# A change to a kernel

A Trainium2 kernel in raw Bass. Each change is traced through the code before it is run; then its result is given, and at the end why.

## The inputs

From the reference program:

~~~python
kernel_name = 'mk_conv_seq_d4_conv_nchw512_r4_b485a4'
~~~

The reference program's inputs, by name, type and shape:

~~~text
x: float32 [2, 128, 16, 16]
L0_conv_gamma: float32 [128]
L0_conv_beta: float32 [128]
L0_conv_wq: float32 [128, 128]
L0_conv_bq: float32 [128]
L0_conv_wk: float32 [128, 128]
L0_conv_bk: float32 [128]
L0_conv_wv: float32 [128, 128]
L0_conv_bv: float32 [128]
L0_conv_wp: float32 [128, 128]
L0_conv_bp: float32 [128]
L1_conv_Wq: float32 [16, 128]
L1_conv_bq: float32 [16]
L1_conv_Wk: float32 [16, 128]
L1_conv_bk: float32 [16]
L1_conv_Wv: float32 [128, 128]
L1_conv_bv: float32 [128]
L1_conv_gamma_pam: float32 [1]
L1_conv_gamma_cam: float32 [1]
L2_conv_Wq: float32 [192, 128]
L2_conv_Wk: float32 [192, 128]
L2_conv_Wv: float32 [128, 128]
L2_conv_Wout: float32 [128, 128]
L2_conv_bout: float32 [128]
L3_conv_norm_g: float32 [128, 1, 1]
L3_conv_q_w: float32 [128, 128]
L3_conv_q_dw: float32 [128, 1, 3, 3]
L3_conv_k_w: float32 [128, 128]
L3_conv_k_dw: float32 [128, 1, 3, 3]
L3_conv_v_w: float32 [128, 128]
L3_conv_v_dw: float32 [128, 1, 3, 3]
L3_conv_out_w: float32 [128, 128]
L3_conv_out_norm_g: float32 [128, 1, 1]
L3_conv_ff_g1: float32 [128, 1, 1]
L3_conv_ff_w1: float32 [256, 128]
L3_conv_ff_g2: float32 [256, 1, 1]
L3_conv_ff_w2: float32 [128, 256]
~~~

## The kernel

This version passes the check below. Parts that the changes do not touch are left out, as marked.

~~~python
import concourse.bass as bass
from concourse import mybir
from contextlib import ExitStack
NB = 2
C = 128
H = W = 16
N = H * W
NT = N // 128
CQ = C // 8
HEADS, D = 8, 16
QUAD = 32
HG = C // QUAD
NG = HEADS // HG
EMB = 64
HID = 2 * C
TAPS = 9
GN_GROUP = 4
EPS_GN, EPS_LN = 1e-6, 1e-5
PACK_A = [("gmean", C),
          ("gamma", 1), ("beta", 1), ("bq0", 1), ("bk0", 1), ("bv0", 1), ("bp0", 1),
          ("bq1", 1), ("bk1", 1), ("bv1", 1), ("gpam", 1), ("gcam", 1), ("bout", 1),
          ("norm_g", 1), ("out_norm_g", 1), ("ff_g1", 1), ("ff_g2", 2),
          ("wqT0", C), ("wkT0", C), ("wv0", C), ("wpT0", C), ("ident", C)]
FIRST_A = PACK_A[:-5]
PACK_B = [("wqT1", C), ("wkT1", C), ("wvT1", C),
          ("wqx", C), ("wkx", C), ("wqe", C), ("wke", C), ("emb", N), ("headcol", HEADS),
          ("wvx", NG * C), ("wout", C)]
PACK_C = [("w1x1T", 3 * C), ("cmean", C), ("headmask", C), ("outwT", C), ("w1T", HID), ("w2T", HID), ("kdw", TAPS)]
def places(pack):
    at, out = 0, {}
    for name, width in pack:
        out[name] = (at, at + width)
        at += width
    return out, at
def build(nc, x, pack_a, pack_b, pack_c, taps, out):
    fp32 = mybir.dt.float32
    ALU = mybir.AluOpType
    ACT = mybir.ActivationFunctionType
    AX = mybir.AxisListType
    with ExitStack() as ctx:
        def sb(name, shape):
            return ctx.enter_context(nc.sbuf_tensor(name, shape, fp32))
        def sem(name):
            return ctx.enter_context(nc.semaphore(name))
        at_a, width_a = places(PACK_A)
        at_b, width_b = places(PACK_B)
        at_c, width_c = places(PACK_C)
        wa, wb, wc = sb("wa", [128, width_a]), sb("wb", [128, width_b]), sb("wc", [128, width_c])
        def A(name):
            return wa[:, at_a[name][0]:at_a[name][1]]
        def B(name):
            return wb[:, at_b[name][0]:at_b[name][1]]
        def K(name):
            return wc[:, at_c[name][0]:at_c[name][1]]
        ident = A("ident")
        tapw = sb("tapw", [128, TAPS * 2 * C])
        convw = sb("convw", [128, TAPS, 2, C])
        wg = sb("wg", [128, 3 * C])
        wpvT = sb("wpvT", [128, C])
        bias0 = sb("bias0", [128, 1])
        gbv = sb("gbv", [128, 1])
        outwc = sb("outwc", [128, C])
        outws = sb("outws", [128, 2])
        w1c = sb("w1c", [128, HID])
        w1g = sb("w1g", [128, HID])
        w2c = sb("w2c", [128, 2, C])
        w2g = sb("w2g", [128, 2, C])
        warm = ctx.enter_context(nc.sbuf_tensor("warm", [128, 512], mybir.dt.bfloat16))
        mhalf = sb("mhalf", [128, 4])
        def per_batch(name, shape):
            return [sb(f"{name}_{b}", shape) for b in range(NB)]
        x0 = per_batch("x0", [128, N])
        st0 = per_batch("st0", [128, 6])
        mv0 = per_batch("mv0", [128, 2])
        gs0 = per_batch("gs0", [128, 2])
        sm0 = per_batch("sm0", [128, 8])
        hn0 = per_batch("hn0", [128, N])
        xb0 = per_batch("xb0", [128, N])
        q0, k0 = per_batch("q0", [128, N]), per_batch("k0", [128, N])
        v0 = per_batch("v0", [128, NT, C])
        nmax = per_batch("nmax", [128, 2 * NT])
        psum_ = per_batch("sums", [128, 2 * NT])
        rsum = per_batch("rsum", [128, 2 * NT])
        p0, pT0 = per_batch("p0", [128, NT, N]), per_batch("pT0", [128, NT, N])
        rb0, t0, x1 = per_batch("rb0", [128, N]), per_batch("t0", [128, N]), per_batch("x1", [128, N])
        xb1 = per_batch("xb1", [128, N])
        q1, k1 = per_batch("q1", [128, N]), per_batch("k1", [128, N])
        v1 = per_batch("v1", [128, NT, C])
        p1, pT1 = per_batch("p1", [128, NT, N]), per_batch("pT1", [128, NT, N])
        rb1, t1, pam = per_batch("rb1", [128, N]), per_batch("t1", [128, N]), per_batch("pam", [128, N])
        pamT = per_batch("pamT", [128, NT, C])
        cmin, csum, cscale = per_batch("cmin", [128, 1]), per_batch("csum", [128, 1]), per_batch("cscale", [128, 2])
        ce, ceT = per_batch("ce", [128, C]), per_batch("ceT", [128, C])
        x2, xb2 = per_batch("x2", [128, N]), per_batch("xb2", [128, N])
        q2, k2 = per_batch("q2", [128, N]), per_batch("k2", [128, N])
        qh2 = per_batch("qh2", [128, HEADS, N])
        v2 = per_batch("v2", [128, NT, NG * C])
        nmax2 = per_batch("nmax2", [128, HEADS, NT])
        sum2, rsum2 = per_batch("sum2", [128, NT, HEADS]), per_batch("rsum2", [128, NT, HEADS])
        rsx2 = per_batch("rsx2", [128, NT, HEADS, D])
        S2_BANKS, T2_BANKS, P2_RING, PT2_RING = 2, 2, 3, 2 * HG
        p2 = [sb(f"p2_{i}", [128, NT, N]) for i in range(P2_RING)]
        pT2 = [sb(f"pT2_{i}", [128, NT, N]) for i in range(PT2_RING)]
        rb2, o2 = per_batch("rb2", [128, N]), per_batch("o2", [128, N])
        x3, xc3 = per_batch("x3", [128, N]), per_batch("xc3", [128, N])
        st3 = per_batch("st3", [128, 4, NT, 6])
        mv3 = per_batch("mv3", [128, 4, NT, 2])
        ve3 = per_batch("ve3", [128, 4, NT])
        rs3 = per_batch("rs3", [128, 4, NT])
        fsh = [per_batch(f"fsh{dx}", [128, H + 2, W]) for dx in range(3)]
        k1x1 = per_batch("k1x1", [128, H, W])
        kacc = per_batch("kacc", [128, 2, H, W])
        kc = per_batch("kc", [128, N])
        nmk, sumk, rsk = per_batch("nmk", [128, 1]), per_batch("sumk", [128, 1]), per_batch("rsk", [128, 2])
        ek, ekT = per_batch("ek", [128, N]), per_batch("ekT", [128, NT, C])
        v3 = per_batch("v3", [128, NT, C])
        mq, sq, rq = (per_batch(n, [128, NT, HEADS]) for n in ("mq", "sq", "rq"))
        qs, eq, qn = (per_batch(n, [128, NT, HEADS, D]) for n in ("qs", "eq", "qn"))
        qT, cm = per_batch("qT", [128, N]), per_batch("cm", [128, C])
        th, s3 = per_batch("th", [128, N]), per_batch("s3", [128, N])
        ycg, x4a, x4 = per_batch("ycg", [128, N]), per_batch("x4a", [128, N]), per_batch("x4", [128, N])
        h3, hT3 = per_batch("h3", [128, NT, HID]), per_batch("hT3", [128, 2, N])
        rb4, fo, y = per_batch("rb4", [128, N]), per_batch("fo", [128, N]), per_batch("y", [128, N])
        bank = [ctx.enter_context(nc.psum_tensor(f"bank{i}", [128, 512], fp32)) for i in range(8)]
        def tiles(t, n=NT):
            return t[:, :].rearrange("p (t c) -> p t c", t=n)
        LA, LB, LC, LD = (bank[6], bank[4]), (bank[3], bank[7]), (bank[2], bank[0]), (bank[5], bank[1])
        STEPS = NB * HEADS
        def head_of(u):
            b, n = divmod(u, HEADS)
            g, i = divmod(n, HG)
            return b, NG * i + g
        NAMES = """a2_in warm_set vec a_in x_in b_in c_in tap_in zeroed mhalf_set wg_done conv_w wpv_p wpv_w bias0_w gbv_w outw_c w1g_w w1c_w
            w2g_w w2m_p w2c_w gin0_d g0_p ve0_d rstd0_d hn0_d q0_p k0_p v0_p q0_d k0_d v0_d s0_p max0_d e0_d
            rs0_d t0_p pT0_d rb0_p rb0_d pv0_p x1_d q1_p k1_p v1_p q1_d k1_d v1_d s1_p max1_d e1_d rsg1_d t1_p
            pT1_d rb1_p rb1_d pv1_p pam_d pamT_p pamT_d cen_p min_d ce_d ceT_p ceT_d co_p x2_d q2_p k2_p v2_p
            q2_d k2_d v2_d s2_p e2_d t2_p pT2e_d pT2o_d pv2_p rs2_d qh2_d rsx2_d f0_d f2_d rb2_p rb2_d o2_d w2_p
            x3_d x3T_p ve3_d rs3_d mean3_p xc3_d rb3_p f_d k3m_d ek_d ekT_p ekT_d v3_d qs_d eq_d qn_d qT_p qT_d
            ctx_p cm_d o3_p th_d s3_d yc_p yT_p ycg_d ve4_d rs4_d rb4_p x4_d x4T_p ve5_d rs5_d h_p h_d ve6_d
            rs6_d rb6_p rb6_d hT_p hT_d ff_p y_d stored max2_d k1x1_p k1x1_d v3_p q3_p""".split()
        s = {n: sem(n) for n in NAMES}
        block = ctx.enter_context(nc.Block())
        @block.sync
        def _(sp):
            sp.dma_start(x0[0][:, :], x[0].rearrange("c h w -> c (h w)")).then_inc(s["x_in"], 16)
            first = at_a[FIRST_A[-1][0]][1]
            sp.dma_start(wa[:, 0:first], pack_a[:, 0:first]).then_inc(s["a_in"], 16)
            sp.dma_start(wa[:, first:width_a], pack_a[:, first:width_a]).then_inc(s["a2_in"], 16)
            sp.dma_start(wb[:, :], pack_b).then_inc(s["b_in"], 16)
            sp.dma_start(wc[:, :], pack_c).then_inc(s["c_in"], 16)
            for b in range(NB):
                sp.wait_ge(s["y_d"], b + 1)
                sp.dma_start(out[b].rearrange("c h w -> c (h w)"), y[b][:, :]).then_inc(s["stored"], 16)
            sp.wait_ge(s["stored"], 16 * NB)
        @block.gpsimd
        def _(pool):
            nc.gpsimd.memset(mhalf[:, :], -0.5).then_inc(s["mhalf_set"], 1)
            for b in range(NB):
                for dx in range(3):
                    nc.gpsimd.memset(fsh[dx][b][:, :, :], 0.0).then_inc(s["zeroed"], 1)
            pool.wait_ge(s["mhalf_set"], 1)
            def inverse_root(dst, src, ready, done, b, width):
                pool.wait_ge(ready, b + 1)
                nc.gpsimd.tensor_tensor(dst, src, mhalf[:, 0:width], ALU.pow).then_inc(done, 1)
            for b in range(NB):
                inverse_root(sm0[b][:, 2:3], sm0[b][:, 1:2], s["ve0_d"], s["rstd0_d"], b, 1)
            pool.wait_ge(s["wg_done"], 1)
            pool.wait_ge(s["tap_in"], 16)
            for t in range(TAPS):
                nc.gpsimd.tensor_tensor(convw[:, t, :, :].rearrange("p a o -> p (a o)"), wg[:, C:3 * C],
                                        tapw[:, t * 2 * C:(t + 1) * 2 * C], ALU.mult).then_inc(s["conv_w"], 1)
            for u in range(NB * HEADS):
                b, h = head_of(u)
                pool.wait_ge(s["q2_d"], b + 1)
                nc.gpsimd.tensor_scalar(qh2[b][:, h, :], q2[b][:, :], B("headcol")[:, h:h + 1], 1.0,
                                        ALU.mult, ALU.mult).then_inc(s["qh2_d"], 1)
            for b in range(NB):
                nc.gpsimd.memset(kacc[b][:, 1, :, :], 0.0).then_inc(s["zeroed"], 1)
            def rs2_widen(b):
                pool.wait_ge(s["rs2_d"], b + 1)
                nc.gpsimd.tensor_copy(rsx2[b][:, :, :, :], rsum2[b][:, :, :].unsqueeze(3).broadcast_to([128, NT, HEADS, D])).then_inc(s["rsx2_d"], 1)
            def root(n, ready, done):
                return lambda b: inverse_root(rs3[b][:, n, :], ve3[b][:, n, :], ready, done, b, NT)
            root3, root4 = root(0, s["ve3_d"], s["rs3_d"]), root(1, s["ve4_d"], s["rs4_d"])
            root5, root6 = root(2, s["ve5_d"], s["rs5_d"]), root(3, s["ve6_d"], s["rs6_d"])
            def shift_right_edge(b):
                pool.wait_ge(s["f_d"], b + 1)
                nc.gpsimd.tensor_copy(fsh[2][b][:, 1:H + 1, 0:W - 1], fsh[1][b][:, 1:H + 1, 1:W]).then_inc(s["f2_d"], 1)
            for stage, b in ((rs2_widen, 0), (root3, 0), (shift_right_edge, 0), (rs2_widen, 1), (root3, 1), (shift_right_edge, 1),
                             (root4, 0), (root5, 0), (root4, 1), (root6, 0), (root5, 1), (root6, 1)):
                stage(b)
        @block.scalar
        def _(act):
            act.dma_start(x0[1][:, :], x[1].rearrange("c h w -> c (h w)")).then_inc(s["x_in"], 16)
            act.dma_start(tapw[:, :], taps.partition_broadcast(128)).then_inc(s["tap_in"], 16)
            def exps(b, src, dst, nm, sums, max_d, e_d):
                act.wait_ge(max_d, b + 1)
                for t in range(NT):
                    nc.scalar.activation(dst[b][:, t, :], tiles(src)[:, t, :], ACT.Exp, bias=nm[:, t:t + 1],
                                         accum_out=sums[:, t:t + 1]).then_inc(e_d, 1)
            for b in range(NB):
                act.wait_ge(s["k0_p"], b + 1)
                nc.scalar.activation(k0[b][:, :], bank[4 * b + 1][:, 0:N], ACT.Identity, bias=A("bk0")).then_inc(s["k0_d"], 1)
                act.wait_ge(s["v0_p"], b + 1)
                nc.scalar.activation(v0[b][:, :, :], tiles(bank[4 * b + 2], 4)[:, 0:NT, :], ACT.Copy).then_inc(s["v0_d"], 1)
            for b in range(NB):
                exps(b, bank[4 * b + 3], p0, nmax[b][:, 0:NT], psum_[b][:, 0:NT], s["max0_d"], s["e0_d"])
            for b in range(NB):
                act.wait_ge(s["rb0_p"], b + 1)
                nc.scalar.activation(rb0[b][:, :], bank[4 * b + 1][:, 0:N], ACT.Copy).then_inc(s["rb0_d"], 1)
            for b in range(NB):
                act.wait_ge(s["k1_p"], b + 1)
                nc.scalar.activation(k1[b][:, :], bank[4 * b + 1][:, 0:N], ACT.Identity, bias=A("bk1")).then_inc(s["k1_d"], 1)
                act.wait_ge(s["v1_p"], b + 1)
                nc.scalar.activation(v1[b][:, :, :], tiles(bank[4 * b + 3], 4)[:, 0:NT, :], ACT.Copy).then_inc(s["v1_d"], 1)
            for b in range(NB):
                exps(b, bank[4 * b + 2], p1, nmax[b][:, NT:2 * NT], psum_[b][:, NT:2 * NT], s["max1_d"], s["e1_d"])
            for b in range(NB):
                act.wait_ge(s["rb1_p"], b + 1)
                nc.scalar.activation(rb1[b][:, :], bank[4 * b + 1][:, 0:N], ACT.Copy).then_inc(s["rb1_d"], 1)
            for b in range(NB):
                act.wait_ge(s["min_d"], b + 1)
                nc.scalar.activation(ce[b][:, :], bank[4 * b + 1][:, 0:C], ACT.Exp, bias=cmin[b][:, :], scale=-1.0,
                                     accum_out=csum[b][:, :]).then_inc(s["ce_d"], 1)
            for b in range(NB):
                act.wait_ge(s["k2_p"], b + 1)
                nc.scalar.activation(k2[b][:, :], bank[4 * b + 1][:, 0:N], ACT.Copy).then_inc(s["k2_d"], 1)
                act.wait_ge(s["v2_p"], b + 1)
                nc.scalar.activation(v2[b][:, :, :], tiles(bank[4 * b + 2]), ACT.Copy).then_inc(s["v2_d"], 1)
            def head_exps(u):
                b, h = head_of(u)
                act.wait_ge(s["max2_d"], u + 1)
                if u >= P2_RING:
                    act.wait_ge(s["t2_p"], u - P2_RING + 1)
                for t in range(NT):
                    nc.scalar.activation(p2[u % P2_RING][:, t, :], tiles(bank[u % S2_BANKS])[:, t, :], ACT.Exp,
                                         bias=nmax2[b][:, h, t:t + 1], accum_out=sum2[b][:, t, h:h + 1]).then_inc(s["e2_d"], 1)
            def head_evac(u):
                act.wait_ge(s["t2_p"], u + 1)
                if u >= PT2_RING:
                    act.wait_ge(s["pv2_p"], (u - PT2_RING) // HG + 1)
                nc.scalar.activation(pT2[u % PT2_RING][:, :, :], tiles(bank[4 + u % T2_BANKS]), ACT.Copy).then_inc(s["pT2o_d"], 1)
            def rb2_evac(b):
                act.wait_ge(s["rb2_p"], b + 1)
                nc.scalar.activation(rb2[b][:, :], LA[b][:, 0:N], ACT.Copy).then_inc(s["rb2_d"], 1)
            def shift_left_edge(b):
                act.wait_ge(s["f_d"], b + 1)
                act.wait_ge(s["zeroed"], 3 * NB)
                nc.scalar.activation(fsh[0][b][:, 1:H + 1, 1:W], fsh[1][b][:, 1:H + 1, 0:W - 1], ACT.Copy).then_inc(s["f0_d"], 1)
            def k1x1_evac(b):
                act.wait_ge(s["k1x1_p"], b + 1)
                nc.scalar.activation(k1x1[b][:, :, :].rearrange("p h w -> p (h w)"), LB[b][:, 0:N], ACT.Copy).then_inc(s["k1x1_d"], 1)
            def q_exp(b):
                act.wait_ge(s["qs_d"], b + 1)
                nc.scalar.activation(eq[b][:, :, :, :], qs[b][:, :, :, :], ACT.Exp).then_inc(s["eq_d"], 1)
            def k_exp(b):
                act.wait_ge(s["k3m_d"], b + 1)
                nc.scalar.activation(ek[b][:, :], kc[b][:, :], ACT.Exp, bias=nmk[b][:, :],
                                     accum_out=sumk[b][:, :]).then_inc(s["ek_d"], 1)
            def ekT_evac(b):
                act.wait_ge(s["ekT_p"], b + 1)
                nc.scalar.activation(ekT[b][:, :, :], tiles(LB[b], 4)[:, 0:NT, :], ACT.Copy).then_inc(s["ekT_d"], 1)
            def v3_evac(b):
                act.wait_ge(s["v3_p"], b + 1)
                nc.scalar.activation(v3[b][:, :, :], tiles(LD[b], 4)[:, 0:NT, :], ACT.Copy).then_inc(s["v3_d"], 1)
            def qT_evac(b):
                act.wait_ge(s["qT_p"], b + 1)
                nc.scalar.activation(qT[b][:, :], LB[b][:, 0:N], ACT.Copy).then_inc(s["qT_d"], 1)
            def o3_tanh(b):
                act.wait_ge(s["o3_p"], b + 1)
                nc.scalar.activation(th[b][:, :], LA[b][:, 0:N], ACT.Tanh, scale=0.5).then_inc(s["th_d"], 1)
            def yc_evac(b):
                act.wait_ge(s["yc_p"], b + 1)
                nc.scalar.activation(ycg[b][:, :], LC[b][:, 0:N], ACT.Copy, scale=A("out_norm_g")).then_inc(s["ycg_d"], 1)
            def gelu(b):
                act.wait_ge(s["rs5_d"], b + 1)
                act.wait_ge(s["h_p"], b + 1)
                for t in range(NT):
                    nc.scalar.activation(h3[b][:, t, :], tiles(LD[b])[:, t, :], ACT.Gelu,
                                         scale=rs3[b][:, 2, t:t + 1]).then_inc(s["h_d"], 1)
            def hT_evac(b):
                act.wait_ge(s["hT_p"], b + 1)
                nc.scalar.activation(hT3[b][:, :, :], tiles(LC[b]), ACT.Copy).then_inc(s["hT_d"], 1)
            def rb6_evac(b):
                act.wait_ge(s["rb6_p"], b + 1)
                nc.scalar.activation(rb4[b][:, :], LB[b][:, 0:N], ACT.Copy).then_inc(s["rb6_d"], 1)
            between = {11: rb2_evac, 15: shift_left_edge, 16: k1x1_evac}
            for u in range(STEPS + 2):
                if u < STEPS:
                    head_exps(u)
                if u >= 2 and u % 2:
                    head_evac(u - 2)
                if u in between:
                    between[u](0)
            for stage, b in ((rb2_evac, 1), (q_exp, 0), (k_exp, 0), (v3_evac, 0), (ekT_evac, 0), (shift_left_edge, 1), (k1x1_evac, 1),
                             (qT_evac, 0), (o3_tanh, 0), (q_exp, 1), (k_exp, 1), (yc_evac, 0),
                             (ekT_evac, 1), (v3_evac, 1), (qT_evac, 1), (o3_tanh, 1), (gelu, 0), (yc_evac, 1),
                             (hT_evac, 0), (rb6_evac, 0), (gelu, 1), (hT_evac, 1), (rb6_evac, 1)):
                stage(b)
        @block.vector
        def _(dve):
            counts = {}
            def vec_done(name):
                counts.setdefault(name, []).append(sum(len(c) for c in counts.values()) + 1)
            def vec_at(name, nth):
                return counts[name][nth - 1]
            def vec_last(name):
                return counts[name][-1]
            def norm_stats(b, n, src, ready, ve_d, count):
                dve.wait_ge(ready, count)
                for t in range(NT):
                    nc.vector.bn_stats(st3[b][:, n, t, :], src(t)).then_inc(s["vec"], 1)
                    vec_done("st")
                dve.wait_ge(s["vec"], vec_last("st"))
                for t in range(NT):
                    nc.vector.bn_aggr(mv3[b][:, n, t, :], st3[b][:, n, t, :]).then_inc(s["vec"], 1)
                    vec_done("mv")
                dve.wait_ge(s["vec"], vec_last("mv"))
                nc.vector.tensor_scalar_add(ve3[b][:, n, :], mv3[b][:, n, :, 1], EPS_LN).then_inc(ve_d, 1)
            def row_max(b, scores, ready, nm, max_d):
                dve.wait_ge(ready, b + 1)
                nc.vector.tensor_reduce(nm, tiles(scores), AX.X, ALU.max, negate=True).then_inc(max_d, 1)
            nc.vector.memset(warm[:, :], 0.0).then_inc(s["warm_set"], 1)
            for b in range(NB):
                dve.wait_ge(s["x_in"], 32)
# ... lines 326 to 376 left out
            for b in range(NB):
                dve.wait_ge(s["e0_d"], NT * (b + 1))
                nc.vector.reciprocal(rsum[b][:, 0:NT], psum_[b][:, 0:NT]).then_inc(s["rs0_d"], 1)
                dve.wait_ge(s["t0_p"], b + 1)
                nc.vector.tensor_copy(pT0[b][:, :, :], tiles(bank[4 * b])).then_inc(s["pT0_d"], 1)
            nc.vector.tensor_mul(gbv[:, :], A("gpam"), A("bv1")).then_inc(s["gbv_w"], 1)
            for b in range(NB):
# ... lines 384 to 401 left out
            for j in range(2):
                nc.vector.tensor_scalar_mul(w2g[:, j, :], tiles(K("w2T"))[:, j, :], A("ff_g2")[:, j:j + 1]).then_inc(s["w2g_w"], 1)
            for b in range(NB):
                dve.wait_ge(s["e1_d"], NT * (b + 1))
# ... lines 406 to 409 left out
                dve.wait_ge(s["t1_p"], b + 1)
                nc.vector.tensor_copy(pT1[b][:, :, :], tiles(bank[4 * b])).then_inc(s["pT1_d"], 1)
            for b in range(NB):
                dve.wait_ge(s["pv1_p"], b + 1)
# ... lines 414 to 419 left out
            for b in range(NB):
                dve.wait_ge(s["pamT_p"], b + 1)
                nc.vector.tensor_copy(pamT[b][:, :, :], tiles(bank[4 * b], 4)[:, 0:NT, :]).then_inc(s["pamT_d"], 1)
            for b in range(NB):
                dve.wait_ge(s["cen_p"], b + 1)
                nc.vector.tensor_reduce(cmin[b][:, :], bank[4 * b + 1][:, 0:C], AX.X, ALU.min).then_inc(s["min_d"], 1)
            for b in range(NB):
                dve.wait_ge(s["ceT_p"], b + 1)
# ... lines 428 to 438 left out
            for b in range(NB):
                dve.wait_ge(s["q2_p"], b + 1)
                nc.vector.tensor_scalar(q2[b][:, :], bank[4 * b][:, 0:N], D ** -0.5, None, ALU.mult).then_inc(s["q2_d"], 1)
            for b in range(NB):
                dve.wait_ge(s["x2_d"], b + 1)
# ... lines 444 to 460 left out
            def head_max(u):
                b, h = head_of(u)
                dve.wait_ge(s["s2_p"], u + 1)
                nc.vector.tensor_reduce(nmax2[b][:, h, :], tiles(bank[u % S2_BANKS]), AX.X, ALU.max, negate=True).then_inc(s["max2_d"], 1)
            def head_evac(u):
                dve.wait_ge(s["t2_p"], u + 1)
                if u >= PT2_RING:
                    dve.wait_ge(s["pv2_p"], (u - PT2_RING) // HG + 1)
                nc.vector.tensor_copy(pT2[u % PT2_RING][:, :, :], tiles(bank[4 + u % T2_BANKS])).then_inc(s["pT2e_d"], 1)
            def head_sums(b):
                dve.wait_ge(s["e2_d"], NT * HEADS * (b + 1))
                nc.vector.reciprocal(rsum2[b][:, :, :], sum2[b][:, :, :]).then_inc(s["rs2_d"], 1)
            def o2_norm(b):
                dve.wait_ge(s["rb2_d"], b + 1)
                dve.wait_ge(s["pv2_p"], NG * (b + 1))
                nc.vector.tensor_mul(o2[b][:, :], bank[4 * b + 3][:, 0:N], rb2[b][:, :]).then_inc(s["o2_d"], 1)
            def x3_sum(b):
                dve.wait_ge(s["w2_p"], b + 1)
                dve.wait_ge(s["vec"], vec_at("xb2", b + 1))
                nc.vector.tensor_add(x3[b][:, :], LC[b][:, 0:N], xb2[b][:, :]).then_inc(s["x3_d"], 1)
            def x3_stats(b):
                norm_stats(b, 0, lambda t: tiles(LA[b], 4)[:, t, :], s["x3T_p"], s["ve3_d"], b + 1)
                dve.wait_ge(s["mean3_p"], b + 1)
                nc.vector.tensor_sub(xc3[b][:, :], x3[b][:, :], LB[b][:, 0:N]).then_inc(s["xc3_d"], 1)
            def f_norm(b):
                dve.wait_ge(s["rb3_p"], b + 1)
                dve.wait_ge(s["xc3_d"], b + 1)
                dve.wait_ge(s["zeroed"], 3 * (b + 1))
                nc.vector.tensor_mul(fsh[1][b][:, 1:H + 1, :], xc3[b][:, :].rearrange("p (h w) -> p h w", h=H),
                                     LC[b][:, 0:N].rearrange("p (h w) -> p h w", h=H)).then_inc(s["f_d"], 1)
            def k_taps(b):
                dve.wait_ge(s["k1x1_d"], b + 1)
                order = [(0, 0), (0, -1)] + [(dy, dx) for dy in (-1, 0, 1) for dx in (-1, 0, 1) if (dy, dx) not in ((0, 0), (0, -1))]
                for n, (dy, dx) in enumerate(order):
                    tap = K("kdw")[:, 3 * (dy + 1) + dx + 1:3 * (dy + 1) + dx + 2]
                    oy, ox = slice(max(0, -dy), H - max(0, dy)), slice(max(0, -dx), W - max(0, dx))
                    iy, ix = slice(max(0, dy), H + min(0, dy)), slice(max(0, dx), W + min(0, dx))
                    if n == 1:
                        dve.wait_ge(s["zeroed"], 3 * NB + b + 1)
                    if n >= 2:
                        dve.wait_ge(s["vec"], vec_at("ktap", TAPS * b + n - 1))
                    if n == 0:
                        nc.vector.tensor_scalar_mul(kacc[b][:, 0, :, :], k1x1[b][:, :, :], tap).then_inc(s["vec"], 1)
                    else:
                        acc = kacc[b][:, n % 2, oy, ox]
                        nc.vector.scalar_tensor_tensor(acc, k1x1[b][:, iy, ix], tap, acc, ALU.mult, ALU.add).then_inc(s["vec"], 1)
# ... lines 507 to 513 left out
            def heads(t, b):
                return t[b][:, :, :].unsqueeze(3).broadcast_to([128, NT, HEADS, D])
            def q_max(b):
                dve.wait_ge(s["q3_p"], b + 1)
                q = tiles(LA[b], 4)[:, 0:NT, :].rearrange("p t (h d) -> p t h d", h=HEADS)
                nc.vector.tensor_reduce(mq[b][:, :, :], q, AX.X, ALU.max).then_inc(s["vec"], 1)
                vec_done("mq")
                dve.wait_ge(s["vec"], vec_at("mq", b + 1))
                nc.vector.tensor_tensor(qs[b][:, :, :, :], q, heads(mq, b), ALU.subtract).then_inc(s["qs_d"], 1)
            def q_norm(b):
                dve.wait_ge(s["eq_d"], b + 1)
                nc.vector.reduce_sum(sq[b][:, :, :], eq[b][:, :, :, :], AX.X).then_inc(s["vec"], 1)
                vec_done("sq")
                dve.wait_ge(s["vec"], vec_at("sq", b + 1))
                nc.vector.reciprocal(rq[b][:, :, :], sq[b][:, :, :]).then_inc(s["vec"], 1)
                vec_done("rq")
                dve.wait_ge(s["vec"], vec_at("rq", b + 1))
                nc.vector.tensor_tensor(qn[b][:, :, :, :], eq[b][:, :, :, :], heads(rq, b), ALU.mult).then_inc(s["qn_d"], 1)
            def k_sums(b):
                dve.wait_ge(s["ek_d"], b + 1)
                nc.vector.reciprocal(rsk[b][:, 0:1], sumk[b][:, :]).then_inc(s["vec"], 1)
                vec_done("rkr")
                dve.wait_ge(s["vec"], vec_at("rkr", b + 1))
                nc.vector.tensor_scalar(rsk[b][:, 1:2], rsk[b][:, 0:1], D ** -0.5, None, ALU.mult).then_inc(s["vec"], 1)
                vec_done("rk")
            def context(b):
                dve.wait_ge(s["ctx_p"], b + 1)
                dve.wait_ge(s["vec"], vec_at("rk", b + 1))
                nc.vector.scalar_tensor_tensor(cm[b][:, :], LC[b][:, 0:C], rsk[b][:, 1:2], K("headmask"),
                                               ALU.mult, ALU.mult).then_inc(s["cm_d"], 1)
            def silu(b):
                dve.wait_ge(s["th_d"], b + 1)
                nc.vector.scalar_tensor_tensor(s3[b][:, :], th[b][:, :], 1.0, LA[b][:, 0:N],
                                               ALU.add, ALU.mult).then_inc(s["s3_d"], 1)
            def y_stats(b):
                norm_stats(b, 1, lambda t: tiles(LD[b], 4)[:, t, :], s["yT_p"], s["ve4_d"], b + 1)
            def x4_sum(b):
                dve.wait_ge(s["rb4_p"], b + 1)
                dve.wait_ge(s["ycg_d"], b + 1)
                nc.vector.tensor_mul(x4a[b][:, :], LB[b][:, 0:N], ycg[b][:, :]).then_inc(s["vec"], 1)
                vec_done("x4a")
                dve.wait_ge(s["vec"], vec_at("x4a", b + 1))
                nc.vector.tensor_add(x4[b][:, :], x4a[b][:, :], x3[b][:, :]).then_inc(s["x4_d"], 1)
            def x4_stats(b):
                norm_stats(b, 2, lambda t: tiles(LA[b], 4)[:, t, :], s["x4T_p"], s["ve5_d"], b + 1)
            def h_stats(b):
                norm_stats(b, 3, lambda t: h3[b][:, t, :], s["h_d"], s["ve6_d"], NT * (b + 1))
            def y_sum(b):
                dve.wait_ge(s["ff_p"], b + 1)
                dve.wait_ge(s["rb6_d"], b + 1)
                nc.vector.tensor_mul(fo[b][:, :], LA[b][:, 0:N], rb4[b][:, :]).then_inc(s["vec"], 1)
                vec_done("fo")
                dve.wait_ge(s["vec"], vec_at("fo", b + 1))
                nc.vector.tensor_add(y[b][:, :], fo[b][:, :], x4[b][:, :]).then_inc(s["y_d"], 1)
            between = {8: head_sums, 11: o2_norm, 12: x3_sum, 13: x3_stats, 15: f_norm}
            for u in range(STEPS + 2):
                if u < STEPS:
                    head_max(u)
                if u >= 2 and u % 2 == 0:
                    head_evac(u - 2)
                if u in between:
                    between[u](0)
            for stage, b in ((head_sums, 1), (k_taps, 0), (o2_norm, 1), (q_max, 0), (x3_sum, 1), (x3_stats, 1), (q_norm, 0), (f_norm, 1),
                             (k_sums, 0), (context, 0), (k_taps, 1), (silu, 0), (q_max, 1), (q_norm, 1),
                             (y_stats, 0), (k_sums, 1), (x4_sum, 0), (context, 1), (x4_stats, 0), (silu, 1), (h_stats, 0), (y_stats, 1),
                             (x4_sum, 1), (x4_stats, 1), (y_sum, 0), (h_stats, 1), (y_sum, 1)):
                stage(b)
        @block.tensor
        def _(pe):
            def spread(dst, rows, width=128):
                return nc.tensor.matmul(dst, rows, ident, start=True, stop=True)
            def transposes(dst, src, done):
                for i in range(NT):
                    for t in range(NT):
                        last = nc.tensor.transpose(tiles(dst)[:, i, t * 128:(t + 1) * 128],
                                                   src[:, t, i * 128:(i + 1) * 128], ident)
                last.then_inc(done, 1)
            def keep_clock(n, dst):
                for _ in range(n):
                    nc.tensor.matmul(dst[:, :], warm[:, 0:128], warm[:, :], start=True, stop=True)
            pe.wait_ge(s["warm_set"], 1)
            keep_clock(10, bank[7])
# ... lines 596 to 612 left out
            for b in range(NB):
# ... lines 614 to 616 left out
                for t in range(NT):
                    last = nc.tensor.matmul(tiles(bank[4 * b + 3])[:, t, :], q0[b][:, t * 128:(t + 1) * 128], k0[b][:, :],
                                            start=True, stop=True)
                last.then_inc(s["s0_p"], 1)
            def weigh(b, p, e_d, t_p, rs, rs_d, rb_p):
                pe.wait_ge(e_d, NT * (b + 1))
                transposes(bank[4 * b], p[b], t_p)
                pe.wait_ge(rs_d, b + 1)
                for t in range(NT):
                    last = spread(bank[4 * b + 1][:, t * 128:(t + 1) * 128], rs[:, t:t + 1].broadcast_to([128, 128]))
                last.then_inc(rb_p, 1)
            def mix(b, dst, v, pT, v_d, pT_d, done):
                pe.wait_ge(v_d, b + 1)
                pe.wait_ge(pT_d, b + 1)
                for i in range(NT):
                    last = nc.tensor.matmul(dst, v[b][:, i, :], pT[b][:, i, :], start=(i == 0), stop=(i == NT - 1))
                last.then_inc(done, 1)
            for b in range(NB):
                weigh(b, p0, s["e0_d"], s["t0_p"], rsum[b][:, 0:NT], s["rs0_d"], s["rb0_p"])
            for b in range(NB):
                mix(b, bank[4 * b + 2][:, 0:N], v0, pT0, s["v0_d"], s["pT0_d"], s["pv0_p"])
            pe.wait_ge(s["b_in"], 16)
            for b in range(NB):
# ... lines 640 to 646 left out
            for b in range(NB):
                pe.wait_ge(s["q1_d"], b + 1)
                pe.wait_ge(s["k1_d"], b + 1)
                for t in range(NT):
                    last = nc.tensor.matmul(tiles(bank[4 * b + 2])[:, t, :], q1[b][:, t * 128:(t + 1) * 128], k1[b][:, :],
                                            start=True, stop=True)
                last.then_inc(s["s1_p"], 1)
            for b in range(NB):
                weigh(b, p1, s["e1_d"], s["t1_p"], rsum[b][:, NT:2 * NT], s["rsg1_d"], s["rb1_p"])
            for b in range(NB):
                mix(b, bank[4 * b + 3][:, 0:N], v1, pT1, s["v1_d"], s["pT1_d"], s["pv1_p"])
            for b in range(NB):
                pe.wait_ge(s["pam_d"], b + 1)
# ... lines 660 to 677 left out
            for b in range(NB):
                pe.wait_ge(s["x2_d"], b + 1)
                for n, (wx, done) in enumerate((("wqx", s["q2_p"]), ("wkx", s["k2_p"]))):
                    nc.tensor.matmul(bank[4 * b + n][:, 0:N], B(wx), x2[b][:, :], start=False, stop=True).then_inc(done, 1)
                for t in range(NT):
                    last = nc.tensor.matmul(tiles(bank[4 * b + 2])[:, t, :], x2[b][:, t * 128:(t + 1) * 128], B("wvx"),
                                            start=True, stop=True)
                last.then_inc(s["v2_p"], 1)
            pe.wait_ge(s["c_in"], 16)
            pe.wait_ge(s["w1g_w"], 1)
            pe.wait_ge(s["w2g_w"], 2)
            nc.tensor.matmul(bank[3][:, 0:HID], K("cmean"), w1g[:, :], start=True, stop=True)
            for j in range(2):
                last = nc.tensor.matmul(bank[3][:, HID:HID + C], K("cmean"), w2g[:, j, :], start=(j == 0), stop=(j == 1))
            last.then_inc(s["w2m_p"], 1)
            pe.wait_ge(s["q2_d"], NB)
            pe.wait_ge(s["k2_d"], NB)
            def head_scores(u):
                b, h = head_of(u)
                if u >= S2_BANKS:
                    pe.wait_ge(s["e2_d"], NT * (u - S2_BANKS + 1))
                pe.wait_ge(s["qh2_d"], u + 1)
                for t in range(NT):
                    last = nc.tensor.matmul(tiles(bank[u % S2_BANKS])[:, t, :], qh2[b][:, h, t * 128:(t + 1) * 128], k2[b][:, :],
                                            start=True, stop=True)
                last.then_inc(s["s2_p"], 1)
            def head_transposes(u):
                pe.wait_ge(s["e2_d"], NT * (u + 1))
                if u >= T2_BANKS:
                    pe.wait_ge(s["pT2e_d"] if u % 2 == 0 else s["pT2o_d"], (u - T2_BANKS) // 2 + 1)
                transposes(bank[4 + u % T2_BANKS], p2[u % P2_RING], s["t2_p"])
            def group_mix(grp):
                b, g = divmod(grp, NG)
                pe.wait_ge(s["pT2e_d"], 2 * (grp + 1))
                pe.wait_ge(s["pT2o_d"], 2 * (grp + 1))
                pe.wait_ge(s["v2_d"], b + 1)
                pe.wait_ge(s["w2c_w"], 2)
                for kt in range(NT):
                    for i in range(HG):
                        last = nc.tensor.matmul(bank[4 * b + 3][QUAD * i:QUAD * (i + 1), 0:N],
                                                v2[b][:, kt, g * C + QUAD * i:g * C + QUAD * (i + 1)],
                                                pT2[(grp * HG + i) % PT2_RING][:, kt, :], start=(g == 0 and kt == 0),
                                                stop=(g == NG - 1 and kt == NT - 1), tile_position=(0, QUAD * i), skip_group_check=True)
                last.then_inc(s["pv2_p"], 1)
            def column_spread(dst, rows, done):
                for t in range(NT):
                    last = spread(dst[:, t * 128:(t + 1) * 128], rows(t))
                last.then_inc(done, 1)
            def rb2_spread(b):
                pe.wait_ge(s["rsx2_d"], b + 1)
                pe.wait_ge(s["v2_d"], NB)
                column_spread(LA[b], lambda t: rsx2[b][:, t, :, :].rearrange("p h d -> p (h d)"), s["rb2_p"])
            def w2_out(b):
                pe.wait_ge(s["o2_d"], b + 1)
                nc.tensor.matmul(LC[b][:, 0:N], B("wout"), o2[b][:, :], start=True, stop=True).then_inc(s["w2_p"], 1)
            def x3_transposes(b):
                pe.wait_ge(s["x3_d"], b + 1)
                for t in range(NT):
                    last = nc.tensor.transpose(LA[b][:, t * C:(t + 1) * C], x3[b][:, t * 128:(t + 1) * 128], ident)
                last.then_inc(s["x3T_p"], 1)
                nc.tensor.matmul(LB[b][:, 0:N], K("cmean"), x3[b][:, :], start=True, stop=True).then_inc(s["mean3_p"], 1)
            def rb3_spread(b):
                pe.wait_ge(s["rs3_d"], b + 1)
                column_spread(LC[b], lambda t: rs3[b][:, 0, t:t + 1].broadcast_to([128, 128]), s["rb3_p"])
            def k_1x1(b):
                pe.wait_ge(s["f_d"], b + 1)
                nc.tensor.matmul(LB[b][:, 0:N], wg[:, 0:C], fsh[1][b][:, 1:H + 1, :].rearrange("p h w -> p (h w)"),
                                 start=True, stop=True).then_inc(s["k1x1_p"], 1)
            def conv(dst, b, j, which, done):
                pe.wait_ge(s["conv_w"], TAPS)
                for n, (dx, dy) in enumerate((dx, dy) for dx in (1, 0, 2) for dy in range(3)):
                    if dx == 0 and dy == 0:
                        pe.wait_ge(s["f0_d"], b + 1)
                    if dx == 2 and dy == 0:
                        pe.wait_ge(s["f2_d"], b + 1)
                    row = dy + j * (H // NT)
                    last = nc.tensor.matmul(dst[:, j * C:(j + 1) * C], fsh[dx][b][:, row:row + H // NT, :].rearrange("p h w -> p (h w)"),
                                            convw[:, 3 * dy + dx, which, :], start=(n == 0), stop=(n == TAPS - 1))
                if j == NT - 1:
                    last.then_inc(done, 1)
            def conv_q0(b):
                conv(LA[b], b, 0, 0, s["q3_p"])
            def conv_q1(b):
                conv(LA[b], b, 1, 0, s["q3_p"])
            def conv_v0(b):
                if b == 0:
                    pe.wait_ge(s["pT2o_d"], STEPS // 2)
                conv(LD[b], b, 0, 1, s["v3_p"])
            def conv_v1(b):
                conv(LD[b], b, 1, 1, s["v3_p"])
            def ek_transposes(b):
                pe.wait_ge(s["ek_d"], b + 1)
                for t in range(NT):
                    last = nc.tensor.transpose(LB[b][:, t * C:(t + 1) * C], ek[b][:, t * 128:(t + 1) * 128], ident)
                last.then_inc(s["ekT_p"], 1)
            def ctx_product(b):
                pe.wait_ge(s["ekT_d"], b + 1)
                pe.wait_ge(s["v3_d"], b + 1)
                for t in range(NT):
                    last = nc.tensor.matmul(LC[b][:, 0:C], ekT[b][:, t, :], v3[b][:, t, :], start=(t == 0), stop=(t == NT - 1))
                last.then_inc(s["ctx_p"], 1)
            def q_transposes(b):
                pe.wait_ge(s["qn_d"], b + 1)
                pe.wait_ge(s["ekT_d"], b + 1)
                for t in range(NT):
                    last = nc.tensor.transpose(LB[b][:, t * 128:(t + 1) * 128],
                                               qn[b][:, t, :, :].rearrange("p h d -> p (h d)"), ident)
                last.then_inc(s["qT_p"], 1)
            def o3_product(b):
                pe.wait_ge(s["cm_d"], b + 1)
                pe.wait_ge(s["qT_d"], b + 1)
                nc.tensor.matmul(LA[b][:, 0:N], cm[b][:, :], qT[b][:, :], start=True, stop=True).then_inc(s["o3_p"], 1)
            def y_products(b):
                pe.wait_ge(s["outw_c"], 1)
                pe.wait_ge(s["s3_d"], b + 1)
                for t in range(NT):
                    last = nc.tensor.matmul(LD[b][:, t * C:(t + 1) * C], s3[b][:, t * 128:(t + 1) * 128], outwc[:, :],
                                            start=True, stop=True)
                last.then_inc(s["yT_p"], 1)
                nc.tensor.matmul(LC[b][:, 0:N], outwc[:, :], s3[b][:, :], start=True, stop=True).then_inc(s["yc_p"], 1)
            def rb4_spread(b):
                pe.wait_ge(s["rs4_d"], b + 1)
                column_spread(LB[b], lambda t: rs3[b][:, 1, t:t + 1].broadcast_to([128, 128]), s["rb4_p"])
            def h_products(b):
                pe.wait_ge(s["x4_d"], b + 1)
                pe.wait_ge(s["w1c_w"], 1)
                for t in range(NT):
                    last = nc.tensor.transpose(LA[b][:, t * C:(t + 1) * C], x4[b][:, t * 128:(t + 1) * 128], ident)
                last.then_inc(s["x4T_p"], 1)
                for t in range(NT):
                    last = nc.tensor.matmul(tiles(LD[b])[:, t, :], x4[b][:, t * 128:(t + 1) * 128], w1c[:, :], start=True, stop=True)
                last.then_inc(s["h_p"], 1)
            def h_transposes(b):
                pe.wait_ge(s["h_d"], NT * (b + 1))
                transposes(LC[b], h3[b], s["hT_p"])
            def ff_product(b):
                pe.wait_ge(s["hT_d"], b + 1)
                for j in range(2):
                    last = nc.tensor.matmul(LA[b][:, 0:N], w2c[:, j, :], hT3[b][:, j, :], start=(j == 0), stop=(j == 1))
                last.then_inc(s["ff_p"], 1)
            def rb6_spread(b):
                pe.wait_ge(s["rs6_d"], b + 1)
                column_spread(LB[b], lambda t: rs3[b][:, 3, t:t + 1].broadcast_to([128, 128]), s["rb6_p"])
            between = {10: rb2_spread, 12: w2_out, 13: x3_transposes, 14: rb3_spread, 15: k_1x1, 16: conv_q0, 17: conv_q1}
# ... lines 822 to 855 left out
    def pad(w):
        return np.concatenate([w, np.zeros((w.shape[0], C - w.shape[1]), f)], axis=1)
    def head_groups(w):
        o = np.zeros((w.shape[0], NG, HG, NG, D), f)
        for n in range(NG):
            o[:, n, :, n, :] = w.reshape(-1, HG, NG, D)[:, :, n, :]
        return o.reshape(-1, NG * C)
# ... lines 863 to 882 left out
    def pack(names):
        at, width = places(names)
        o = np.zeros((128, width), f)
        for name, (lo, hi) in at.items():
            a = cols[name].reshape(cols[name].shape[0], hi - lo)
            o[:a.shape[0], lo:hi] = a
        return o
# ... lines 890 to 892 left out
def kernel(**inputs):
# ... lines 894 to 899 left out
    for name, a in _layout(inputs).items():
        a = _np.ascontiguousarray(a)
        arrays[f"in_{name}"] = a
        args.append(nc.dram_tensor(f"in_{name}", a.shape, _mybir.dt.from_np(a.dtype), kind="ExternalInput").ap())
    args.append(nc.dram_tensor("out_0", (NB, C, H, W), _mybir.dt.float32, kind="ExternalOutput").ap())
# ... lines 905 to 907 left out
~~~

## The check

Each version is built for the chip and then run in the instruction-level simulator with its race detector on. The run must end, and the outputs must be finite and agree with the reference within bounds. A version can fail by a data race, a semaphore race, a deadlock, NaN or inf, wrong values, a read of memory that it has not written, or a refusal by the build. The simulator fills memory that was never written with NaN and refuses most reads of bytes that still belong to an earlier tile. The race detector takes semaphore waits and drains, with what follows from them, as order. Queue order serves between TensorE's matmuls and transposes, except in the row-tile case below; on another engine it does not order a compute instruction's write after an earlier compute instruction's read, whatever the distance. It also counts as data races, when nothing orders them, two engines on one PSUM bank and 32-partition quadrant, reads included; two matmuls from different row tiles of one tiling mode into one bank and quadrant; and two Pool instructions in which different Q7 cores both read or both write the same 16 partitions, the cores being counted from each operand's start partition. A wait on an engine's compute instruction covers its earlier compute instructions. Most reads of SBUF or PSUM bytes last written under another tensor's name are refused, padding included.

## Change 1, to the kernel above

~~~diff
--- before.py
+++ after.py
@@ -14,6 +14,8 @@
 EMB = 64
 HID = 2 * C
 TAPS = 9
+PARTS = 3
+PAIRS = C // D
 GN_GROUP = 4
 EPS_GN, EPS_LN = 1e-6, 1e-5
 PACK_A = [("gmean", C),
@@ -40,6 +42,8 @@
     with ExitStack() as ctx:
         def sb(name, shape):
             return ctx.enter_context(nc.sbuf_tensor(name, shape, fp32))
+        def sb16(name, shape):
+            return ctx.enter_context(nc.sbuf_tensor(name, shape, mybir.dt.bfloat16))
         def sem(name):
             return ctx.enter_context(nc.semaphore(name))
         at_a, width_a = places(PACK_A)
@@ -65,7 +69,7 @@
         w1g = sb("w1g", [128, HID])
         w2c = sb("w2c", [128, 2, C])
         w2g = sb("w2g", [128, 2, C])
-        warm = ctx.enter_context(nc.sbuf_tensor("warm", [128, 512], mybir.dt.bfloat16))
+        warm = sb16("warm", [128, 512])
         mhalf = sb("mhalf", [128, 4])
         def per_batch(name, shape):
             return [sb(f"{name}_{b}", shape) for b in range(NB)]
@@ -86,14 +90,17 @@
         xb1 = per_batch("xb1", [128, N])
         q1, k1 = per_batch("q1", [128, N]), per_batch("k1", [128, N])
         v1 = per_batch("v1", [128, NT, C])
-        p1, pT1 = per_batch("p1", [128, NT, N]), per_batch("pT1", [128, NT, N])
+        p1, pT1 = p0, pT0
         rb1, t1, pam = per_batch("rb1", [128, N]), per_batch("t1", [128, N]), per_batch("pam", [128, N])
         pamT = per_batch("pamT", [128, NT, C])
         cmin, csum, cscale = per_batch("cmin", [128, 1]), per_batch("csum", [128, 1]), per_batch("cscale", [128, 2])
         ce, ceT = per_batch("ce", [128, C]), per_batch("ceT", [128, C])
         x2, xb2 = per_batch("x2", [128, N]), per_batch("xb2", [128, N])
         q2, k2 = per_batch("q2", [128, N]), per_batch("k2", [128, N])
-        qh2 = per_batch("qh2", [128, HEADS, N])
+        qh2 = sb("qh2", [128, HEADS, N])
+        parts2, rest2 = [sb16(f"parts2_{n}", [128, PARTS, N]) for n in "qk"], [sb(f"rest2_{n}", [128, N]) for n in "qk"]
+        stack2 = [sb16(f"stack2_{n}", [128, HEADS, N]) for n in "qk"]
+        stacks_dram = [nc.dram_tensor(f"stacks_{n}", (HEADS, D, PAIRS, N), mybir.dt.bfloat16, kind="Internal").ap() for n in "qk"]
         v2 = per_batch("v2", [128, NT, NG * C])
         nmax2 = per_batch("nmax2", [128, HEADS, NT])
         sum2, rsum2 = per_batch("sum2", [128, NT, HEADS]), per_batch("rsum2", [128, NT, HEADS])
@@ -137,7 +144,7 @@
             q2_d k2_d v2_d s2_p e2_d t2_p pT2e_d pT2o_d pv2_p rs2_d qh2_d rsx2_d f0_d f2_d rb2_p rb2_d o2_d w2_p
             x3_d x3T_p ve3_d rs3_d mean3_p xc3_d rb3_p f_d k3m_d ek_d ekT_p ekT_d v3_d qs_d eq_d qn_d qT_p qT_d
             ctx_p cm_d o3_p th_d s3_d yc_p yT_p ycg_d ve4_d rs4_d rb4_p x4_d x4T_p ve5_d rs5_d h_p h_d ve6_d
-            rs6_d rb6_p rb6_d hT_p hT_d ff_p y_d stored max2_d k1x1_p k1x1_d v3_p q3_p""".split()
+            rs6_d rb6_p rb6_d hT_p hT_d ff_p y_d stored part_d rest_d parts_d spilled stack_in max2_d k1x1_p k1x1_d v3_p q3_p""".split()
         s = {n: sem(n) for n in NAMES}
         block = ctx.enter_context(nc.Block())
         @block.sync
@@ -148,6 +155,17 @@
             sp.dma_start(wa[:, first:width_a], pack_a[:, first:width_a]).then_inc(s["a2_in"], 16)
             sp.dma_start(wb[:, :], pack_b).then_inc(s["b_in"], 16)
             sp.dma_start(wc[:, :], pack_c).then_inc(s["c_in"], 16)
+            for n in range(2):
+                sp.wait_ge(s["parts_d"], n + 1)
+                rows = stacks_dram[n].rearrange("h d j n -> (h d) j n")
+                for j in range(0, PAIRS, PARTS):
+                    width = min(PARTS, PAIRS - j)
+                    src = parts2[n][:, 0:width, :] if n else parts2[n][:, j // PARTS:j // PARTS + 1, :].broadcast_to([128, width, N])
+                    sp.dma_start(rows[:, j:j + width, :], src).then_inc(s["spilled"], 16)
+            sp.wait_ge(s["spilled"], 16 * 2 * -(-PAIRS // PARTS))
+            for g in range(NG):
+                for n in range(2):
+                    sp.dma_start(stack2[n][:, g::NG, :], stacks_dram[n][g::NG].rearrange("h d j n -> (d j) h n")).then_inc(s["stack_in"], 16)
             for b in range(NB):
                 sp.wait_ge(s["y_d"], b + 1)
                 sp.dma_start(out[b].rearrange("c h w -> c (h w)"), y[b][:, :]).then_inc(s["stored"], 16)
@@ -169,10 +187,10 @@
             for t in range(TAPS):
                 nc.gpsimd.tensor_tensor(convw[:, t, :, :].rearrange("p a o -> p (a o)"), wg[:, C:3 * C],
                                         tapw[:, t * 2 * C:(t + 1) * 2 * C], ALU.mult).then_inc(s["conv_w"], 1)
-            for u in range(NB * HEADS):
+            for u in range(HEADS):
                 b, h = head_of(u)
-                pool.wait_ge(s["q2_d"], b + 1)
-                nc.gpsimd.tensor_scalar(qh2[b][:, h, :], q2[b][:, :], B("headcol")[:, h:h + 1], 1.0,
+                pool.wait_ge(s["q2_d"], 1)
+                nc.gpsimd.tensor_scalar(qh2[:, h, :], q2[b][:, :], B("headcol")[:, h:h + 1], 1.0,
                                         ALU.mult, ALU.mult).then_inc(s["qh2_d"], 1)
             for b in range(NB):
                 nc.gpsimd.memset(kacc[b][:, 1, :, :], 0.0).then_inc(s["zeroed"], 1)
@@ -284,7 +302,16 @@
             def rb6_evac(b):
                 act.wait_ge(s["rb6_p"], b + 1)
                 nc.scalar.activation(rb4[b][:, :], LB[b][:, 0:N], ACT.Copy).then_inc(s["rb6_d"], 1)
-            between = {11: rb2_evac, 15: shift_left_edge, 16: k1x1_evac}
+            def first_parts(b):
+                act.wait_ge(s["q2_d"], NB)
+                act.wait_ge(s["k2_d"], NB)
+                for n, src in enumerate((q2[1], k2[1])):
+                    nc.scalar.activation(parts2[n][:, 0, :], src[:, :], ACT.Copy).then_inc(s["part_d"], 1)
+            def second_parts(b):
+                for n in range(2):
+                    act.wait_ge(s["rest_d"], n + 1)
+                    nc.scalar.activation(parts2[n][:, 1, :], rest2[n][:, :], ACT.Copy).then_inc(s["part_d"], 1)
+            between = {0: first_parts, 1: second_parts, 11: rb2_evac, 15: shift_left_edge, 16: k1x1_evac}
             for u in range(STEPS + 2):
                 if u < STEPS:
                     head_exps(u)
@@ -565,7 +592,15 @@
                 vec_done("fo")
                 dve.wait_ge(s["vec"], vec_at("fo", b + 1))
                 nc.vector.tensor_add(y[b][:, :], fo[b][:, :], x4[b][:, :]).then_inc(s["y_d"], 1)
-            between = {8: head_sums, 11: o2_norm, 12: x3_sum, 13: x3_stats, 15: f_norm}
+            def rests(b):
+                for n, src in enumerate((q2[1], k2[1])):
+                    dve.wait_ge(s["part_d"], n + 1)
+                    nc.vector.tensor_sub(rest2[n][:, :], src[:, :], parts2[n][:, 0, :]).then_inc(s["rest_d"], 1)
+            def third_parts(b):
+                for n in range(2):
+                    dve.wait_ge(s["part_d"], n + 3)
+                    nc.vector.tensor_sub(parts2[n][:, 2, :], rest2[n][:, :], parts2[n][:, 1, :]).then_inc(s["parts_d"], 1)
+            between = {0: rests, 1: third_parts, 8: head_sums, 11: o2_norm, 12: x3_sum, 13: x3_stats, 15: f_norm}
             for u in range(STEPS + 2):
                 if u < STEPS:
                     head_max(u)
@@ -696,9 +731,14 @@
                 b, h = head_of(u)
                 if u >= S2_BANKS:
                     pe.wait_ge(s["e2_d"], NT * (u - S2_BANKS + 1))
-                pe.wait_ge(s["qh2_d"], u + 1)
-                for t in range(NT):
-                    last = nc.tensor.matmul(tiles(bank[u % S2_BANKS])[:, t, :], qh2[b][:, h, t * 128:(t + 1) * 128], k2[b][:, :],
+                if b == 0:
+                    pe.wait_ge(s["qh2_d"], u + 1)
+                    queries, keys = qh2, k2[b][:, :]
+                else:
+                    pe.wait_ge(s["stack_in"], 16 * 2 * ((u - HEADS) // HG + 1))
+                    queries, keys = stack2[0], stack2[1][:, h, :]
+                for t in range(NT):
+                    last = nc.tensor.matmul(tiles(bank[u % S2_BANKS])[:, t, :], queries[:, h, t * 128:(t + 1) * 128], keys,
                                             start=True, stop=True)
                 last.then_inc(s["s2_p"], 1)
             def head_transposes(u):
~~~

### Trace

1. Hunks, in order.
   - Constants `PARTS = 3`, `PAIRS = C // D` = 8.
   - `sb16` helper; `warm` goes through it with the same shape and dtype.
   - `p1, pT1 = p0, pT0`: attention 1 reuses the buffers of attention 0.
   - `qh2` shrinks to one buffer. New: `parts2` and `stack2` (bf16), `rest2` (fp32), `stacks_dram` (internal DRAM).
   - Semaphores `part_d rest_d parts_d spilled stack_in`.
   - SP: six spill DMAs, a wait, and four `stack2` loads, all before the output stores.
   - Pool: the masked queries are built for batch 0 only.
   - ACT: `first_parts` at u=0, `second_parts` at u=1.
   - DVE: `rests` at u=0, `third_parts` at u=1.
   - PE `head_scores`: batch 1 reads `stack2` after a wait on `stack_in`.

2. Space. Removed per partition: p1 and pT1, 4 x 2048 = 8192 bytes, and one qh2, 8192; together 16384. Added: parts2 2 x 1536 = 3072, rest2 2 x 1024 = 2048, stack2 2 x 4096 = 8192; together 13312. The total shrinks by 3072 bytes.

3. Aliased p0/p1. Can ACT overwrite p0 while PE still transposes it? `exps(b, bank[4 * b + 2], p1, ...)` waits on `max1_d`, which DVE raises after `s1_p`. PE raises `s1_p` after the transposes of p0 and both first `mix` calls, and a wait on an engine's compute instruction covers its earlier compute instructions. For pT0, DVE's `tensor_copy(pT1[b]...)` waits on `t1_p`, later still on PE than the mix that read pT0. The two DVE writes of that buffer are ordered through PE's `pT0_d` wait and `t1_p`. The names are the same tensor objects, so no byte is read under a foreign name. This closes.

4. Splitting chain. ACT u=0: `head_exps(0)`, then `act.wait_ge(s["q2_d"], NB)` and `k2_d` at 2, then parts2[0][:,0], parts2[1][:,0], with part_d = 1, 2. DVE u=0: `head_max(0)`, then `rests` waits part_d 1, 2 and reads q2[1], k2[1] and part 0. DVE's own earlier q2 write is ordered through ACT's q2_d wait, and the k2 write by ACT is covered by part_d. rest_d = 1, 2. ACT u=1: after `head_exps(1)`, it waits rest_d 1, 2 and writes part 1, with part_d = 3, 4. DVE u=1: `part_d` at n+3 = 3, 4, then part 2 is written and parts_d = 1, 2. DVE's rest2 read after its own write is ordered by rest_d, ACT, part_d. Every piece is written before it is read.

5. Can that chain cycle? `rests` stands before `head_max(1)` on DVE and needs ACT's `first_parts`, which sits behind `head_exps(0)`, which needs only max2_d = 1. `second_parts` sits behind `head_exps(1)`, which needs max2_d = 2, raised by DVE before `third_parts`. Each waits on something already issued ahead. PE first needs the stacks at u=8, and SP needs only parts_d = 2 from u=1. No cycle.

6. Operands. The ACT copies and DVE subtractions have SBUF inputs and bf16 SBUF outputs, one or two inputs each; the PSUM write rule does not apply. The score matmul takes bf16 on both sides with fp32 output in bank u % 2, 256 columns per t, 512 in all: one bank. DMAs carry bf16 to bf16, with no cast on SP.

7. Spill indices. j = 0, 3, 6, widths 3, 3, 2. For q (n=0) `j // PARTS` gives parts 0, 1, 2 broadcast; for k, parts 0..width-1. Pairs: (0,0),(0,1),(0,2),(1,0),(1,1),(1,2),(2,0),(2,1). Only the (2,2) product is dropped, about 2^-32 relative or smaller, so the values stand. Each DRAM row (h d) receives all eight j slots exactly once. A source may repeat with step 0.

8. Reload indices. `stacks_dram[n][g::NG]` is (4, 16, 8, 256), rearranged to (d j)=128, h=4, n=256; d has step 2048 and j step 256, so they merge. The destination `stack2[n][:, g::NG, :]` is [128, 4, 256], head g+2i. `head_of(u)` for u=8..11 gives h = 0, 2, 4, 6 (g=0), and for 12..15 gives 1, 3, 5, 7 (g=1). Contraction over 16 x 8 rows sums d and pairs. The partition order h*D+d of q2 depends on the left-out `_layout`; nothing printed contradicts it.

9. The `spilled` count. DMAs: 2 x 3 = 6, increments total 96. Wait: `16 * 2 * -(-8 // 3)` = 16*2*3 = 96. The full sum is awaited, so a mix of increments cannot meet it early, and the DRAM reads come after all writes.

10. The `stack_in` count. The four loads are issued back to back with no wait between: (g0,q), (g0,k), (g1,q), (g1,k), each `.then_inc(s["stack_in"], 16)`, total 64. PE waits `16 * 2 * ((u - HEADS) // HG + 1)`: u=8 gives 32, u=11 gives 32, u=12 gives 64, u=15 gives 64. Question: does 32 imply that both g0 loads have landed? The Trainium skill's DMA page says a DMA's 16 counts come from engines that finish independently, that completion is not FIFO per issuing engine, and that two DMAs in flight sharing one semaphore can pass a wait before the first has fully landed. With 64 increments in flight, engines that are ahead can post counts for the g1 loads while a slower one still writes the g0 rows. Nothing makes SP hold the g1 loads until PE has met 32. So different increments can satisfy the wait at 32. The suspicion holds.

11. Does another edge order the g0 loads before the u=8 matmul? PE's other waits there are e2_d and the earlier q2_d/k2_d, none downstream of the loads. The read of `stack2[0][:, 0, ...]` rests on that wait alone. The wait at 64 is sound.

12. Other shared DMA semaphores: x_in is awaited at its full 32 by DVE; a_in, a2_in, b_in and c_in carry one DMA each; `stored` is awaited at the full 32. None has a partial wait over loads in flight, so stack_in is the only one.

13. Pool hunk. u = 0..7, all b=0, `q2_d` at 1 covers q2[0]; headcol is ordered because the q2 product on PE followed b_in. PE awaits qh2_d u+1 only for u < 8, and eight increments are made. The dropped batch 1 waits on qh2_d guarded only batch 1 queries; the k2 read is covered by `k2_d` at NB, and the stacks carry their own copies. `zeroed` keeps its count of 3*NB plus NB.

14. Weighing. The splitting, spill, aliasing and space close. The remaining fault is the wait at `stack_in` 32 while four DMAs on that semaphore are in flight. It is present in the program on every schedule, since the SP queue issues all four without a wait. The stale read it permits would be a data race, but the root is a wait that different increments can meet, so the forecast is a semaphore race at the first batch 1 head.

Verdict before the run: it fails with a semaphore race (chance of passing: 9 in 100).

### Result

The version failed with a semaphore race.

~~~text
SemaphoreRace: PE (I-991) waits for semaphore $237 stack_in >= 32, which can be met by SP (I-66) (incremented it to 16), SP (I-67) (incremented it to 32) and also by SP (I-68) (incremented it to 48), SP (I-69) (incremented it to 64): on hardware the wait may pass after either.
~~~

## Trying a fix

Step 10 found this. PE (I-991) waits for `stack_in` >= 32, counting the g=0 loads (I-66, I-67, to 16 and 32), while the g=1 loads (I-68, I-69, to 48 and 64) are in flight. SP must hold those until 32 is met; PE's counts may then stay.

~~~diff
--- before.py
+++ after.py
@@ -165,4 +165,6 @@
             sp.wait_ge(s["spilled"], 16 * 2 * -(-PAIRS // PARTS))
             for g in range(NG):
+                if g:
+                    sp.wait_ge(s["stack_in"], 16 * 2 * g)
                 for n in range(2):
                     sp.dma_start(stack2[n][:, g::NG, :], stacks_dram[n][g::NG].rearrange("h d j n -> (d j) h n")).then_inc(s["stack_in"], 16)
~~~

At SP's wait only the two g=0 loads have been issued, so 32 means both have landed. The increments to 48 and 64 come after those counted, which makes PE's wait at 32 safe; 64 remains the full sum. No semaphore or buffer is added. SP's wait needs only its own loads, so no cycle appears. What remains is a hidden fault in the reload layout or the left-out lines, a small risk. Chance of passing: 90 in 100.

The patched version passed the check.

The pass confirms the cure: SP issues the g=1 loads only after both g=0 loads have landed. It does not confirm behaviour on a chip, where the patched version was not run. "SP must hold those until 32 is met" is too strong, since a semaphore for each half would serve too. The wait therefore adds more order than needed and gives up the overlap of the two pairs of loads.

## Why change 1 failed

A partial count of DMA increments is sound only if every increment outside it is ordered after the wait, or after the increments that it counts; the message and the Trainium skill's DMA page both rest on this. Before the change, `qh2_d` came from one engine, Pool, one count per head, and `k2_d` guarded the keys. A chip could be harmed too: the skill page records stale partitions from this pattern on trn2. Here the early matmul would read `stack2` rows not yet landed.

The trace in hindsight. The trace's forecast was right. Step 10 decided it by setting the 32 awaited at u = 8 against 64 increments in flight, and step 11 found no other edge ordering the loads before the matmul. One detail of step 6 is false: the subtractions in `rests` write `rest2`, which is fp32, so not every output there is bf16. This has no bearing on the fault. The recounts hold: 16384 bytes removed against 13312 added, 96 on `spilled`, and the eight part pairs. Step 8's partition order of `q2` rested on the left-out `_layout`. The pass of the patched version, which keeps the aliasing, the splitting chain, the spill and the reload indices, settles those doubts for the check.

To carry over. When a change puts several DMAs on one semaphore and waits for a partial count, compare each wait with everything that may be in flight; a wait is sound when every increment that it does not count is ordered after the wait, or after the increments that it counts. A wait for the full sum leaves no increment uncounted.
